# A change to a kernel

A Trainium2 kernel in raw Bass. Each change is traced through the code before it is run; then its result is given, and at the end why.

## The inputs

From the reference program:

~~~python
kernel_name = 'mk_metaformer_d1_conv_nchw512_r2_175e06'
~~~

The reference program's inputs, by name, type and shape:

~~~text
x: float32 [2, 256, 32, 32]
L0_conv_q_w1: float32 [128, 256]
L0_conv_q_g1: float32 [128]
L0_conv_q_b1: float32 [128]
L0_conv_q_w2: float32 [128, 128]
L0_conv_q_g2: float32 [128]
L0_conv_q_b2: float32 [128]
L0_conv_k_w1: float32 [128, 512]
L0_conv_k_g1: float32 [128]
L0_conv_k_b1: float32 [128]
L0_conv_k_w2: float32 [128, 128]
L0_conv_k_g2: float32 [128]
L0_conv_k_b2: float32 [128]
L0_conv_v_w: float32 [128, 512]
L0_conv_v_g: float32 [128]
L0_conv_v_b: float32 [128]
L0_conv_o_w: float32 [256, 128]
L0_conv_o_g: float32 [256]
L0_conv_o_b: float32 [256]
L0_ffn_Wg: float32 [256, 8]
L0_ffn_W1: float32 [8, 256, 1024]
L0_ffn_b1: float32 [8, 1024]
L0_ffn_W2: float32 [8, 1024, 256]
L0_ffn_b2: float32 [8, 256]
~~~

## The kernel

This version passes the check below. Parts that the changes do not touch are left out, as marked.

~~~python
from contextlib import ExitStack
import concourse.bass as bass
from concourse import mybir
F32 = mybir.dt.float32
F32R = mybir.dt.float32r
I32 = mybir.dt.int32
U32 = mybir.dt.uint32
ALU = mybir.AluOpType
ACT = mybir.ActivationFunctionType
AX = mybir.AxisListType
P = 128
B, C, N = 2, 256, 1024
TC = 128
KC = C // P
TOK = B * N
NBLK = TOK // P
UNIT = 512
UNITS = TOK // UNIT
BLKU = UNIT // P
E, H = 8, 1024
HJ = H // P
MBLK = TOK // P
LEAST = 2
BLOCKS = 2 * TOK // P + LEAST * E
TMAX = BLOCKS // 2
WIDE = 3
TILE = WIDE * P
TILES = TMAX + 3
SLOTS = TILES * WIDE
HALF = NBLK // 2
ROW = C + E
RING = 4
WCOLS = KC * H + HJ * C
PIECE = WCOLS // HJ
SCALE = float(TC) ** -0.5
CHAN_EPS, TOK_EPS, GATE_EPS = 1e-6, 1e-5, 1e-6
def metaformer_kernel(nc, x_tok_d, q1_d, q2_d, k1_d, k2_d, v_d, o_d, aff_d, og_d, ob_d,
                      wg_d, w1_d, b1_d, w2_d, b2_d, out_d):
    ctx = ExitStack()
    with ctx:
        def sb(name, shape, dt=F32, stack=ctx):
            return stack.enter_context(nc.sbuf_tensor(name, shape, dt))
        def sem(name):
            return ctx.enter_context(nc.semaphore(name))
        xs_d = nc.dram_tensor("xn_rows", (TOK, ROW), F32, kind="Internal").ap()
# ... lines 46 to 66 left out
        aff = sb("aff", [P, 10])
        w_g = sb("w_g", [P, KC, E])
        b1t = sb("b1t", [P, E * HJ])
        x1 = sb("x1", [P, NBLK, C])
        xn2 = sb("xn2", [P, NBLK, ROW])
        w_raw0 = sb("w_raw0", [P, WCOLS])
        with ExitStack() as s:
            xt2 = sb("xt2", [P, NBLK, KC, P], stack=s)
        w_raw = [w_raw0, sb("w_raw1", [P, WCOLS])]
        with ExitStack() as s:
            x_cn = sb("x_cn", [P, KC, TOK], stack=s)
            expx = [sb(f"expx{i}", [P, N], stack=s) for i in range(2)]
# ... lines 79 to 92 left out
            pt_hi = [sb(f"pt_hi{i}", [P, N // P, UNIT], F32R, s) for i in range(2)]
            pt_lo = [sb(f"pt_lo{i}", [P, N // P, UNIT], F32R, s) for i in range(2)]
        s_w = ctx.enter_context(ExitStack())
        w_hi = [sb(f"w_hi{i}", [P, WCOLS], F32R, s_w) for i in range(2)]
        w_lo = [sb(f"w_lo{i}", [P, WCOLS], F32R, s_w) for i in range(2)]
        with ExitStack() as s:
            qk = [[sb(f"{n}{b}", [P, N], F32R, s) for n in ("q_hi", "q_lo", "k_hi", "k_lo")] for b in range(B)]
            vt = [[sb(f"{n}{b}", [P, N // P, TC], F32R, s) for n in ("vt_hi", "vt_lo")] for b in range(B)]
# ... lines 101 to 106 left out
        h_hi = sb("h_hi", [P, HJ, TILE], F32R, s_t)
        h_lo = sb("h_lo", [P, HJ, TILE], F32R, s_t)
        x_hi = sb("x_hi", [P, KC, TILE], F32R, s_t)
        x_lo = sb("x_lo", [P, KC, TILE], F32R, s_t)
        b2b = sb("b2b", [P, E * C], stack=s_t)
        sb("pad", [P, 4 * TOK + 2 * NBLK * TC + 2 * N - (RING + 2 * HJ + 2 * KC) * TILE - E * C], stack=s_t)
        score_next = sb("score_next", [P, WIDE, E])
        score = sb("score", [P, WIDE, E])
# ... lines 115 to 123 left out
        y_sum = sb("y_sum", [P, WIDE, C], stack=s_y2)
        y_out = sb("y_out", [P, WIDE, C], stack=s_y2)
# ... lines 126 to 164 left out
        before = sb("before", [P, 2, E + 1])
# ... lines 166 to 172 left out
        flags = sb("flags", [1, E])
        bounds = sb("bounds", [1, 2, E], I32)
# ... lines 175 to 189 left out
        banks = ctx.enter_context(nc.psum_tensor("banks", [P, 8, 512], F32))
        x_loaded = [sem(f"x_loaded{u}") for u in range(UNITS)]
        wq_loaded = sem("wq_loaded")
        conv_loaded = sem("conv_loaded")
        bias_loaded = sem("bias_loaded")
        w_loaded = [sem(f"w_loaded{i}") for i in range(2)]
        consts_made = sem("consts_made")
        ones_made = sem("ones_made")
        pool_step = sem("pool_step")
# ... lines 199 to 257 left out
        bounds_ready = sem("bounds_ready")
# ... lines 259 to 261 left out
        x_gathered = sem("x_gathered")
# ... lines 263 to 268 left out
        gelu_done = sem("gelu_done")
# ... lines 270 to 275 left out
        y_added = sem("y_added")
# ... lines 277 to 280 left out
        whi_done = sem("whi_done")
        w_split = sem("w_split")
        block = ctx.enter_context(nc.Block())
        PROJ = ([(kind, b + i) for b in (0, 2) for kind in ("q1", "q2") for i in range(2)]
                + [(kind, b + i) for b in (0, 2) for kind, i in
                   (("k1", 0), ("v", 0), ("k1", 1), ("v", 1), ("k2", 0), ("k2", 1))])
        AT = {item: n for n, item in enumerate(PROJ)}
        GROUPS = NBLK // BLKU
        CTX_BANK = [6, 6, 6, 0]
        O_BANK = [7, 7, 7, 7, 1, 2, 3, 1]
        XT_BANK = [7, 7, 7, 5, 6, 7, 0, 5]
        LG_BANK, RANK_BANK, INV_BANK, TABLE_BANK = (4, 3), (2, 1), 6, 7
        TURN_BANK = [4, 6, 4, 6]
        DVE_NORMS = 2
        POOL_HOTS = 6
        O_STEP = [9, 10, 14, 15]
        def expert_bounds(eng, e):
            word = eng.value_load(bounds[0:1, 0, e:e + 1], min_val=4, max_val=4 * TMAX + 3)
            return word // 4, word % 4 // 2, word % 2
        def load_expert(sp, e):
            raw = w_raw[e % 2]
            sp.dma_start(raw[:, 0:KC * H].rearrange("p (k h) -> p k h", k=KC),
                         w1_d[e].rearrange("(k p) h -> p k h", p=P)).then_inc(w_loaded[e % 2], 16)
            sp.dma_start(raw[:, KC * H:].rearrange("p (j d) -> p j d", j=HJ),
                         w2_d[e].rearrange("(j p) d -> p j d", p=P)).then_inc(w_loaded[e % 2], 16)
        @block.sync
        def _(sp):
            def load_rows(u):
                sp.dma_start(x1[:, u * BLKU:(u + 1) * BLKU, :],
                             x_tok_d[u * UNIT:(u + 1) * UNIT, :].rearrange("(p j) c -> p j c", j=BLKU)
                             ).then_inc(x_loaded[u], 16)
            load_rows(0)
            load_rows(1)
            sp.dma_start(w_q1[:, :, :], q1_d.rearrange("(k p) o -> p k o", p=P)).then_inc(wq_loaded, 16)
            load_rows(2)
            load_rows(3)
            sp.dma_start(w_q2[:, :], q2_d).then_inc(wq_loaded, 16)
            sp.dma_start(aff[:, :], aff_d).then_inc(wq_loaded, 16)
            for dst, src in ((w_k1, k1_d), (w_v, v_d), (w_g, wg_d)):
                sp.dma_start(dst[:, :, :], src.rearrange("(k p) o -> p k o", p=P)).then_inc(conv_loaded, 16)
            for dst, src in ((w_k2, k2_d), (w_o, o_d),
                             (og, og_d.partition_broadcast(P)), (ob, ob_d.partition_broadcast(P))):
                sp.dma_start(dst[:, :], src).then_inc(conv_loaded, 16)
            sp.dma_start(b1t[:, :], b1_d).then_inc(bias_loaded, 16)
            load_expert(sp, 0)
            sp.wait_ge(pv_ready, GROUPS)
            sp.dma_start(b2b[:, :], b2_d.partition_broadcast(P)).then_inc(bias_loaded, 16)
            def store_rows(half):
                sp.wait_ge(xn2_ready, (4, 12)[half])
                sp.wait_ge(xn2_more, 4)
                sp.wait_ge(scores_ready, half + 1)
                sp.dma_start(xs_d[half * HALF * P:(half + 1) * HALF * P, :]
                             .rearrange("(u p j) c -> p u (j c)", p=P, j=BLKU),
                             xn2[:, half * HALF:(half + 1) * HALF, :].rearrange("p (u j) c -> p u (j c)", j=BLKU)
                             ).then_inc(xs_stored, 16)
            store_rows(0)
            sp.wait_ge(x1_ready, NBLK)
            sp.dma_start(out_d[0:TOK, :].rearrange("(u p j) c -> p u (j c)", p=P, j=BLKU),
                         x1[:, :, :].rearrange("p (u j) c -> p u (j c)", j=BLKU)).then_inc(x1_stored, 16)
            store_rows(1)
            sp.wait_ge(lg_ready, NBLK // 2)
            load_expert(sp, 1)
            for e in range(2, E):
                sp.wait_ge(w_split, HJ * (e - 1))
                if e == 2:
                    sp.wait_ge(x_gathered, 16 * WIDE)
                load_expert(sp, e)
        @block.gpsimd
        def _(pool):
            pool.memset(ident[:, :], 0.0).then_inc(pool_step, 1)
            pool.memset(below[:, :], -1.0).then_inc(pool_step, 1)
# ... lines 352 to 378 left out
            def row_norm(u):
                pool.wait_ge(rstd_ready, u + 1)
                for i in range(u * BLKU + DVE_NORMS, (u + 1) * BLKU):
                    pool.tensor_scalar(xn2[:, i, 0:C], x1[:, i, :], mv1[:, i, 0:1], rstd1[:, i:i + 1],
                                       ALU.subtract, ALU.mult).then_inc(normed_more, 1)
# ... lines 384 to 388 left out
            def then(ins):
                steps[0] += 1
                ins.then_inc(newton_step, 1)
                pool.wait_ge(newton_step, steps[0])
# ... lines 393 to 402 left out
            def token_norm(g):
                pool.wait_ge(nmr_ready, g + 1)
                for i in range(g * BLKU + 2, (g + 1) * BLKU):
                    pool.tensor_scalar(xn2[:, i, 0:C], x1[:, i, :], rstd_i[:, i:i + 1].bitcast(F32), nmr[:, i:i + 1],
                                       ALU.mult, ALU.add).then_inc(xn2_more, 1)
            def expert_scores(half):
                pool.wait_ge(norm_ready, half + 1)
                then(pool.tensor_tensor(topg[:, :, :], topp[:, :, :].rearrange("p i k -> p k i"),
                                        g2[:, :].unsqueeze(1).broadcast_to([P, 2, HALF]), ALU.mult))
                then(pool.tensor_tensor(scored[:, :, :, :], hot_e[:, :, :, :],
                                        topg[:, :, :].unsqueeze(3).broadcast_to([P, 2, HALF, E]), ALU.mult))
                pool.tensor_tensor(xn2[:, half * HALF:(half + 1) * HALF, C:], scored[:, 0, :, :], scored[:, 1, :, :],
                                   ALU.add).then_inc(scores_ready, 1)
            def w_low(k):
                c = slice(k * PIECE, (k + 1) * PIECE)
                pool.wait_ge(whi_done, k + 1)
                pool.tensor_tensor(w_lo[0][:, c], w_raw[0][:, c], w_hi[0][:, c].bitcast(F32),
                                   ALU.subtract).then_inc(w_split, 1)
            def row_hots(half):
                pool.wait_ge(rq_ready, half + 1)
                if half:
                    pool.wait_ge(inv_ready, half)
                for i in range(POOL_HOTS):
                    pool.tensor_scalar(hot_r[:, 0, i, :], iota_r[:, :], rf[:, 0, i:i + 1], None, ALU.is_equal
                                       ).then_inc(hot_r_ready, 1)
# ... lines 428 to 441 left out
            def gather(n):
                pool.tensor_copy(idx_in[:, :], row_in[:, bass.ds(n, 1), :].rearrange("p a w -> p (a w)")
                                 ).then_inc(idx_in_set, 1)
                pool.wait_ge(idx_in_set, n + 1)
                pool.sem_inc(gathers_begun, 1)
                for i in range(WIDE):
                    pool.indirect_dma_start(xg[:, i, :], None, xs_d,
                                            bass.IndirectOffsetOnAxis(ap=idx_in[:, i:i + 1], axis=0)
                                            ).then_inc(x_gathered, 16)
            def keep_scores(n):
                pool.wait_ge(x_gathered, (n + 1) * (16 * WIDE))
                pool.sem_inc(scores_begun, 1)
                pool.tensor_copy(score_next[:, :, :], xg[:, :, C:]).then_inc(scores_kept, 1)
            def move_scores(n):
                pool.wait_ge(scores_kept, n + 1)
                pool.sem_inc(scores_begun, 1)
                pool.tensor_copy(score[:, :, :], score_next[:, :, :]).then_inc(scores_moved, 1)
            pool.wait_ge(slots_ready, 1)
            pool.wait_ge(xs_stored, 32)
            gather(0)
            pool.wait_ge(bounds_ready, 2)
            t0, odd0 = 0, 0
            keep_scores(0)
            move_scores(0)
            pool.wait_ge(xg_turned, 1)
            gather(1)
            pool.wait_ge(slots_ready, 2)
            pool.wait_ge(x1_stored, 16)
            def tile(t, e, block, width):
                pool.wait_ge(scores_moved, t + 1)
                keep_scores(t + 1)
                pool.wait_ge(scores_kept, t + 2)
                pool.wait_ge(xg_turned, t + 2)
                gather(t + 2)
                pool.wait_ge(y_added, block * 16 + 16)
                pool.tensor_copy(idx_out[:, :], row_out[:, bass.ds(t, 1), :].rearrange("p a w -> p (a w)")
                                 ).then_inc(idx_out_set, 1)
                pool.wait_ge(idx_out_set, t + 1)
                pool.sem_inc(y_free, 1)
                pool.wait_ge(y_weighted, t + 2)
                pool.sem_inc(adds_begun, 1)
                for i in range(width):
                    pool.indirect_dma_start(out_d, bass.IndirectOffsetOnAxis(ap=idx_out[:, i:i + 1], axis=0),
                                            y_out[:, i, :], None, compute_op=ALU.add).then_inc(y_added, 16)
                move_scores(t + 1)
            for e in range(E):
                t1, odd, more = expert_bounds(pool, e)
                odd1 = pool.value_load(bounds[0:1, 1, e:e + 1], min_val=0, max_val=E)
                with pool.If(odd):
                    tile(t0, e, t0 * 2 + odd0, WIDE)
                with pool.Else():
                    tile(t0, e, t0 * 2 + odd0, 2)
                with pool.If(more):
                    with pool.Fori(t0 + 1, t1) as t:
                        tile(t, e, t * 2 + odd1, 2)
                t0 = t1
                odd0 = odd1
            pool.wait_ge(y_added, t1 * 32 + odd1 * 16 + 16)
            pool.wait_ge(x_gathered, (t1 + 2) * (16 * WIDE))
        @block.scalar
        def _(act):
            act.wait_ge(consts_made, 13)
            act.activation(warm[:, :], eps_c[:, :], ACT.Sqrt)
            def root(u):
                act.wait_ge(var_ready, BLKU * (u + 1))
                act.activation(rstd1[:, u * BLKU:(u + 1) * BLKU], mv1[:, u * BLKU:(u + 1) * BLKU, 1], ACT.Sqrt,
                               bias=eps_c[:, :]).then_inc(std_ready, 1)
            def channels(u):
                act.wait_ge(xn_turned, u + 1)
                act.activation(x_cn[:, :, u * UNIT:(u + 1) * UNIT], banks[:, TURN_BANK[u]:TURN_BANK[u] + 2, :],
                               ACT.Copy).then_inc(xcn_ready, 1)
            def take(kind, u):
                n = AT[kind, u]
# ... lines 515 to 528 left out
            def vt_high(u):
                act.wait_ge(vt_ready, u + 1)
                act.activation(vt[u // 2][0][:, u % 2 * BLKU:(u % 2 + 1) * BLKU, :],
                               banks[:, 5 + u % 2, :].rearrange("p (i c) -> p i c", i=BLKU), ACT.Copy
                               ).then_inc(vt_hi_done, 1)
            def global_exp(b):
                act.wait_ge(gmax_ready, b + 1)
                for k in range(KC):
                    if b:
                        act.wait_ge(gvec_ready, b)
                    act.activation(expx[k][:, :], x_cn[:, k, b * N:(b + 1) * N],
                                   ACT.Exp, bias=gmax[:, b, k:k + 1], accum_out=gsum[:, b, k:k + 1]
                                   ).then_inc(gexp_ready, 1)
# ... lines 542 to 566 left out
            def exp_row(r):
                act.wait_ge(rmax_ready, r + 1)
                if r >= 2:
                    act.wait_ge(t_ready, 2 * (r - 1))
                act.activation(prob[r % 2][:, :].rearrange("p (h m) -> p h m", h=2),
                               banks[:, 2 * (r % 2):2 * (r % 2) + 2, :], ACT.Exp, bias=rneg[:, r:r + 1], scale=SCALE,
                               accum_out=rsum[:, r:r + 1]).then_inc(exp_done, 1)
            def pt_high(r, h):
                g, i = divmod(r, BLKU)
                act.wait_ge(t_ready, 2 * r + h + 1)
                if g >= 2:
                    act.wait_ge(pv_ready, g - 1)
                act.activation(pt_hi[g % 2][:, 4 * h:4 * h + 4, i * P:(i + 1) * P],
                               banks[:, 4 + h, :].rearrange("p (m n) -> p m n", m=4), ACT.Copy
                               ).then_inc(pt_hi_done, 1)
            act.wait_ge(k_split, UNITS)
            def ctx_high(g):
                act.wait_ge(pv_ready, g + 1)
                if g:
                    act.wait_ge(o_ready, 2 * g)
                act.activation(ctx_hi[:, :], banks[:, CTX_BANK[g], :], ACT.Copy).then_inc(ctx_hi_done, 1)
            def token_norm(g):
                act.wait_ge(nmr_ready, g + 1)
                for i in range(g * BLKU, (g + 1) * BLKU if g >= 2 else g * BLKU + 2):
                    act.activation(xn2[:, i, 0:C], x1[:, i, :], ACT.Identity, bias=nmr[:, i:i + 1],
                                   scale=rstd_i[:, i:i + 1].bitcast(F32)).then_inc(xn2_ready, 1)
            def xt_copy(i):
                act.wait_ge(xt_ready, i + 1)
                act.activation(xt2[:, 2 * i:2 * i + 2, :, :],
                               banks[:, XT_BANK[i], :].rearrange("p (i k n) -> p i k n", i=2, k=KC), ACT.Copy
                               ).then_inc(xt_copied, 1)
            def gate_exp(half):
                act.wait_ge(shifted, 2 * half + 2)
                if half:
                    act.wait_ge(norm_ready, half)
                act.activation(gate[:, :, :], low[:, :, :], ACT.Exp).then_inc(expd, 1)
            def w_high(k):
                act.wait_ge(pv_ready, GROUPS)
                act.wait_ge(w_loaded[0], 32)
                c = slice(k * PIECE, (k + 1) * PIECE)
                act.activation(w_hi[0][:, c], w_raw[0][:, c], ACT.Copy).then_inc(whi_done, 1)
            def row_hots(half):
                act.wait_ge(r_neg_ready, half + 1)
                if half:
                    act.wait_ge(inv_ready, half)
                for i in range(HALF):
                    n = half * HALF + i
                    if n >= 2:
                        act.wait_ge(hot_r_more, n - 1)
                    act.activation(apart[:, n % 2, :], iota_r[:, :], ACT.Abs, bias=r_neg[:, i:i + 1]
                                   ).then_inc(r_apart, 1)
                    if i:
                        act.wait_ge(r_apart, n)
                        act.activation(hot_r[:, 1, i - 1, :], apart[:, (n - 1) % 2, :], ACT.Relu, bias=ones[:, 0:1],
                                       scale=-1.0).then_inc(hot_r_more, 1)
                act.wait_ge(r_apart, (half + 1) * HALF)
                act.activation(hot_r[:, 1, HALF - 1, :], apart[:, (HALF - 1) % 2, :], ACT.Relu, bias=ones[:, 0:1],
                               scale=-1.0).then_inc(hot_r_more, 1)
# ... lines 625 to 656 left out
            act.wait_ge(inv_ready, 2)
            act.activation(slot_t[:, :], banks[:, INV_BANK, 0:P], ACT.Copy).then_inc(inv_taken, 1)
            act.activation(warm[:, :], eps_c[:, :], ACT.Gelu)
            def x_high(n):
                act.wait_ge(xg_turned, n + 1)
                act.activation(x_hi[:, :, :], banks[:, 6:8, 0:TILE], ACT.Copy
                               ).then_inc(xhi_done, 1)
            def tile(t, e, width, split):
                w = width * P
                for j in range(HJ):
                    act.wait_ge(l1_ready, t * HJ + (j + 1))
                    act.wait_ge(h_split, t * HJ + (j + 1))
                    bias = b1t[:, e * HJ + j:e * HJ + j + 1]
                    act.activation(h_raw[j % RING][:, 0:w], banks[:, j % RING, 0:w], ACT.Gelu, bias=bias)
                    act.wait_ge(l2_done, t * HJ + (j + 1))
                    act.activation(h_hi[:, j, 0:w], banks[:, j % RING, 0:w], ACT.Gelu, bias=bias
                                   ).then_inc(gelu_done, 1)
                    if split and e + 1 < E:
                        if j == 0:
                            act.wait_ge(w_loaded[(e + 1) % 2], 32 * ((e + 1) // 2 + 1))
                            act.wait_ge(l2_done, t * HJ + HJ)
                        c = slice(j * PIECE, (j + 1) * PIECE)
                        if j == HJ - 1:
                            x_high(t + 1)
                        act.activation(w_hi[(e + 1) % 2][:, c], w_raw[(e + 1) % 2][:, c], ACT.Copy
                                       ).then_inc(whi_done, 1)
                if not (split and e + 1 < E):
                    x_high(t + 1)
            act.sem_inc(gelu_done, RING)
            act.wait_ge(bounds_ready, 2)
            experts = [expert_bounds(act, e) for e in range(E)]
            t0 = 0
            x_high(0)
            act.wait_ge(bias_loaded, 32)
            for e in range(E):
                t1, odd, more = experts[e]
                with act.If(odd):
                    tile(t0, e, WIDE, True)
                with act.Else():
                    tile(t0, e, 2, True)
                with act.If(more):
                    with act.Fori(t0 + 1, t1) as t:
                        tile(t, e, 2, False)
                t0 = t1
        @block.vector
        def _(dve):
            steps = [0]
            def then(ins):
                steps[0] += 1
                ins.then_inc(dve_step, 1)
                dve.wait_ge(dve_step, steps[0])
# ... lines 708 to 716 left out
            def row_stats(u):
                dve.wait_ge(x_loaded[u], 16)
                for i in range(u * BLKU, (u + 1) * BLKU):
                    dve.bn_stats(bst1[:, i, :], x1[:, i, :]).then_inc(dve_step, 1)
                steps[0] += BLKU
                for n, i in enumerate(range(u * BLKU, (u + 1) * BLKU)):
                    dve.wait_ge(dve_step, steps[0] - BLKU + n + 1)
                    dve.bn_aggr(mv1[:, i, :], bst1[:, i, :]).then_inc(var_ready, 1)
# ... lines 725 to 732 left out
            def global_max(b):
                dve.wait_ge(xcn_ready, 2 * b + 2)
                then(dve.tensor_reduce(gmax[:, b, :], x_cn[:, :, b * N:(b + 1) * N], AX.X, ALU.max))
                dve.tensor_scalar(gmax[:, b, :], gmax[:, b, :], -1.0, None, ALU.mult).then_inc(gmax_ready, 1)
# ... lines 737 to 744 left out
            def global_bias(b):
                dve.wait_ge(gproj_ready, b + 1)
                dve.tensor_scalar(kbias[:, b:b + 1], banks[:, 4, 2 * b:2 * b + 1], aff[:, 4:5], aff[:, 5:6],
                                  ALU.mult, ALU.add).then_inc(dve_step, 1)
                dve.tensor_scalar(vbias[:, b:b + 1], banks[:, 4, 2 * b + 1:2 * b + 2], aff[:, 8:9], aff[:, 9:10],
                                  ALU.mult, ALU.add).then_inc(gbias_ready, 1)
                steps[0] += 1
            def split(kind, u, raw, done):
                hi, lo = qk[u // 2][0:2] if kind == "q2" else qk[u // 2][2:4]
                dve.wait_ge(proj_out, AT[kind, u] + 1)
                c = slice(u % 2 * UNIT, (u % 2 + 1) * UNIT)
                then(dve.tensor_copy(hi[:, c], raw[u % 2][:, :]))
                dve.tensor_tensor(lo[:, c], raw[u % 2][:, :], hi[:, c].bitcast(F32), ALU.subtract).then_inc(done, 1)
            def vt_low(u):
                dve.wait_ge(vt_hi_done, u + 1)
                c = slice(u % 2 * BLKU, (u % 2 + 1) * BLKU)
                hi, lo = vt[u // 2]
                dve.tensor_tensor(lo[:, c, :], banks[:, 5 + u % 2, :].rearrange("p (i c) -> p i c", i=BLKU),
                                  hi[:, c, :].bitcast(F32), ALU.subtract).then_inc(vt_split, 1)
            def row_max(r):
                dve.wait_ge(s_ready, r + 1)
                then(dve.tensor_reduce(rmax[:, r:r + 1], banks[:, 2 * (r % 2):2 * (r % 2) + 2, :], AX.XY, ALU.max))
                dve.tensor_scalar(rneg[:, r:r + 1], rmax[:, r:r + 1], -SCALE, None, ALU.mult).then_inc(rmax_ready, 1)
# ... lines 768 to 788 left out
            def pt_low(r, h):
                g, i = divmod(r, BLKU)
                dve.wait_ge(pt_hi_done, 2 * r + h + 1)
                c = pt_hi[g % 2][:, 4 * h:4 * h + 4, i * P:(i + 1) * P]
                dve.tensor_tensor(pt_lo[g % 2][:, 4 * h:4 * h + 4, i * P:(i + 1) * P],
                                  banks[:, 4 + h, :].rearrange("p (m n) -> p m n", m=4), c.bitcast(F32),
                                  ALU.subtract).then_inc(pt_split, 1)
# ... lines 796 to 897 left out
            def column_hot(half, n):
                k, i = divmod(n, HALF)
                b = half * HALF + i
                dve.tensor_scalar(hot_q[:, k, i, :], iota_r[:, :], qf[:, k, i:i + 1], token_id[:, b:b + 1],
                                  ALU.is_equal, ALU.mult).then_inc(hot_q_ready, 1)
# ... lines 903 to 911 left out
            def meanwhile(ins, n):
                steps[0] += 1
                ins.then_inc(dve_step, 1)
                column_hot(1, n)
                dve.wait_ge(dve_step, steps[0])
            dve.wait_ge(y_added, 16)
            def context_low(g):
                dve.wait_ge(ctx_hi_done, g + 1)
                dve.tensor_tensor(ctx_lo[:, :], banks[:, CTX_BANK[g], :], ctx_hi[:, :].bitcast(F32),
                                  ALU.subtract).then_inc(ctx_split, 1)
# ... lines 922 to 969 left out
                              ).then_inc(place_ready, 1)
            then(dve.tensor_scalar(many[:, :], parts[0:1, 0, 1:], 1.0, None, ALU.is_gt))
            then(dve.scalar_tensor_tensor(flags[:, :], parts[0:1, 1, 1:], 2.0, many[:, :], ALU.mult, ALU.add))
            dve.scalar_tensor_tensor(bounds[:, 0, :], before[0:1, 0, 1:], 4.0, flags[:, :], ALU.mult, ALU.add
                                     ).then_inc(bounds_ready, 1)
            dve.tensor_copy(bounds[:, 1, :], before[0:1, 1, 1:]).then_inc(bounds_ready, 1)
            dve.wait_ge(table_ready, 1)
            table = banks[:, TABLE_BANK, 0:SLOTS].rearrange("p (t w) -> p t w", w=WIDE)
            dve.tensor_scalar(row_in[:, :, :], table, -1.0, 0.0, ALU.add, ALU.max).then_inc(slots_ready, 1)
            then(dve.scalar_tensor_tensor(empty[:, :, :], table, 0.0, spare_row[:, :, :], ALU.is_equal, ALU.mult))
            dve.scalar_tensor_tensor(row_out[:, :, :], table, -1.0, empty[:, :, :], ALU.add, ALU.add
                                     ).then_inc(slots_ready, 1)
            dve.wait_ge(bounds_ready, 2)
            experts = [expert_bounds(dve, e) for e in range(E)]
            def x_low(n):
                dve.wait_ge(xhi_done, n + 1)
                dve.tensor_tensor(x_lo[:, :, :], banks[:, 6:8, 0:TILE], x_hi[:, :, :].bitcast(F32),
                                  ALU.subtract).then_inc(x_split, 1)
            def tile(t, e, width, split):
                w = width * P
                for j in range(HJ):
                    dve.wait_ge(gelu_done, t * HJ + (j + 1 + RING))
                    dve.wait_ge(l2_done, t * HJ + (j + 1))
                    dve.tensor_tensor(h_lo[:, j, 0:w], h_raw[j % RING][:, 0:w], h_hi[:, j, 0:w].bitcast(F32),
                                      ALU.subtract).then_inc(h_split, 1)
                    if split and e + 1 < E:
                        c = slice(j * PIECE, (j + 1) * PIECE)
                        if j == HJ - 1:
                            x_low(t + 1)
                        dve.wait_ge(whi_done, HJ * (e + 1) + j + 1)
                        dve.tensor_tensor(w_lo[(e + 1) % 2][:, c], w_raw[(e + 1) % 2][:, c],
                                          w_hi[(e + 1) % 2][:, c].bitcast(F32), ALU.subtract).then_inc(w_split, 1)
                if not (split and e + 1 < E):
                    x_low(t + 1)
                dve.wait_ge(l2_done, t * HJ + 2 * HJ)
                dve.wait_ge(y_weighted, t + 1)
                for i in range(width):
                    ins = dve.tensor_tensor(y_sum[:, i, :], banks[:, 4 + i % 2, i // 2 * C:(i // 2 + 1) * C],
                                            b2b[:, e * C:(e + 1) * C], ALU.add)
                ins.then_inc(y_taken, 1)
                dve.wait_ge(y_free, t + 1)
                dve.wait_ge(scores_moved, t + 1)
                dve.wait_ge(y_taken, t + 2)
                for i in range(width):
                    ins = dve.tensor_scalar(y_out[:, i, :], y_sum[:, i, :], score[:, i, e:e + 1], None, ALU.mult)
                ins.then_inc(y_weighted, 1)
            dve.sem_inc(h_split, RING)
            dve.sem_inc(y_taken, 1)
            dve.sem_inc(y_weighted, 1)
            t0 = 0
            x_low(0)
            dve.wait_ge(bias_loaded, 32)
            for e in range(E):
                t1, odd, more = experts[e]
                with dve.If(odd):
                    tile(t0, e, WIDE, True)
                with dve.Else():
                    tile(t0, e, 2, True)
                with dve.If(more):
                    with dve.Fori(t0 + 1, t1) as t:
                        tile(t, e, 2, False)
                t0 = t1
        @block.tensor
        def _(pe):
            def product3(out, a_hi, a_lo, b_hi, b_lo, start, stop):
                pe.matmul(out, a_hi, b_hi, start=start, stop=False)
                pe.matmul(out, a_hi, b_lo, start=False, stop=False)
                return pe.matmul(out, a_lo, b_hi, start=False, stop=stop)
# ... lines 1038 to 1277 left out
            def turn_x(n):
                pe.wait_ge(x_gathered, (n + 1) * (16 * WIDE))
                for i in range(WIDE):
                    for k in range(KC):
                        ins = pe.transpose(banks[:, 6 + k, i * P:(i + 1) * P], xg[:, i, k * P:(k + 1) * P],
                                           ident[:, :])
                ins.then_inc(xg_turned, 1)
            def layer1(t, e, j, width):
                pe.wait_ge(gelu_done, t * HJ + (j + 1))
                w = width * P
                for k in range(KC):
                    c = slice(k * H + j * P, k * H + (j + 1) * P)
                    ins = product3(banks[:, j % RING, 0:w], w_hi[e % 2][:, c], w_lo[e % 2][:, c], x_hi[:, k, 0:w],
                                   x_lo[:, k, 0:w], k == 0, k == KC - 1)
                ins.then_inc(l1_ready, 1)
            def layer2(t, e, j, width):
                pe.wait_ge(h_split, t * HJ + (j + 1 + RING))
                if j == 0:
                    pe.wait_ge(y_taken, t + 1)
                c = slice(KC * H + j * C, KC * H + (j + 1) * C)
                for i in range(width):
                    r = slice(i * P, (i + 1) * P)
                    out = banks[:, 4 + i % 2, i // 2 * C:(i // 2 + 1) * C]
                    pe.matmul(out, h_hi[:, j, r], w_hi[e % 2][:, c], start=j == 0 and i < 2, stop=False,
                              skip_group_check=width == WIDE)
                    pe.matmul(out, h_hi[:, j, r], w_lo[e % 2][:, c], start=False, stop=False,
                              skip_group_check=width == WIDE)
                    ins = pe.matmul(out, h_lo[:, j, r], w_hi[e % 2][:, c], start=False, stop=j == HJ - 1,
                                    skip_group_check=width == WIDE)
                ins.then_inc(l2_done, 1)
            def tile(t, e, width, new):
                pe.wait_ge(x_split, t + 1)
                if new:
                    pe.wait_ge(w_split, HJ * e + HJ // 2)
                for j in range(RING):
                    layer1(t, e, j, width)
                if new:
                    pe.wait_ge(w_split, HJ * (e + 1))
                for j in range(RING, HJ):
                    layer2(t, e, j - RING, width)
                    layer1(t, e, j, width)
                turn_x(t + 1)
                for j in range(HJ - RING, HJ):
                    layer2(t, e, j, width)
            pe.sem_inc(l2_done, HJ)
            pe.wait_ge(slots_ready, 2)
            for _ in range(10):
                pe.matmul(banks[:, 0, 0:P], ones[:, :], ones[:, :], start=True, stop=True)
            pe.wait_ge(bounds_ready, 2)
            t0 = 0
            turn_x(0)
            for _ in range(8):
                pe.matmul(banks[:, 0, 0:P], ones[:, :], ones[:, :], start=True, stop=True)
            for e in range(E):
                t1, odd, more = expert_bounds(pe, e)
                with pe.If(odd):
                    tile(t0, e, WIDE, True)
                with pe.Else():
                    tile(t0, e, 2, True)
                with pe.If(more):
                    with pe.Fori(t0 + 1, t1) as t:
                        tile(t, e, 2, False)
                t0 = t1
def kernel(**inputs):
    import numpy as np
    import concourse.bacc as bacc
    from concourse.bass_utils import run_bass_kernel_spmd
    a = {k.replace("L0_conv_", "").replace("L0_ffn_", ""): np.asarray(v) for k, v in inputs.items()}
    x = a["x"]
    shape = x.shape
    cn = np.ascontiguousarray(x.reshape(B, C, N))
    tok = np.ascontiguousarray(cn.transpose(0, 2, 1).reshape(TOK, C))
    aff = np.stack([a[n] for n in ("q_g1", "q_b1", "q_g2", "q_b2", "k_g1", "k_b1", "k_g2", "k_b2", "v_g", "v_b")],
                   axis=1)
    arrays = dict(
        x_tok=tok, q1=a["q_w1"].T, q2=a["q_w2"].T, k1=a["k_w1"].T, k2=a["k_w2"].T, v=a["v_w"].T,
        o=a["o_w"].T, aff=aff, og=a["o_g"], ob=a["o_b"], wg=a["Wg"], w1=a["W1"],
        b1=a["b1"].reshape(E, HJ, P).transpose(2, 0, 1).reshape(P, E * HJ), w2=a["W2"],
        b2=a["b2"].reshape(E * C))
    arrays = {f"in_{k}": np.ascontiguousarray(v) for k, v in arrays.items()}
    nc = bacc.Bacc("TRN2", target_bir_lowering=False, num_devices=1)
    args = [nc.dram_tensor(k, v.shape, mybir.dt.from_np(v.dtype), kind="ExternalInput").ap()
            for k, v in arrays.items()]
    out = nc.dram_tensor("out_rows", (TOK + TILE, C), F32, kind="ExternalOutput").ap()
    metaformer_kernel(nc, *args, out)
    rows = run_bass_kernel_spmd(nc, [arrays], core_ids=[0]).results[0]["out_rows"][:TOK]
    return np.ascontiguousarray(rows.reshape(B, N, C).transpose(0, 2, 1)).reshape(shape)
~~~

## The check

Each version is built for the chip and then run in the instruction-level simulator with its race detector on. The run must end, and the outputs must be finite and agree with the reference within bounds. A version can fail by a data race, a semaphore race, a deadlock, NaN or inf, wrong values, a read of memory that it has not written, or a refusal by the build. The simulator fills memory that was never written with NaN and refuses most reads of bytes that still belong to an earlier tile.

## Change 1, to the kernel above

~~~diff
--- before.py
+++ after.py
@@ -67,12 +67,13 @@
         aff = sb("aff", [P, 10])
         w_g = sb("w_g", [P, KC, E])
         b1t = sb("b1t", [P, E * HJ])
+        b1e = sb("b1e", [P, HJ])
         x1 = sb("x1", [P, NBLK, C])
         xn2 = sb("xn2", [P, NBLK, ROW])
-        w_raw0 = sb("w_raw0", [P, WCOLS])
         with ExitStack() as s:
+            sb("w_raw_even", [P, WCOLS], stack=s)
             xt2 = sb("xt2", [P, NBLK, KC, P], stack=s)
-        w_raw = [w_raw0, sb("w_raw1", [P, WCOLS])]
+        w_raw = sb("w_raw", [P, 2, WCOLS])
         with ExitStack() as s:
             x_cn = sb("x_cn", [P, KC, TOK], stack=s)
             expx = [sb(f"expx{i}", [P, N], stack=s) for i in range(2)]
@@ -93,8 +94,8 @@
             pt_hi = [sb(f"pt_hi{i}", [P, N // P, UNIT], F32R, s) for i in range(2)]
             pt_lo = [sb(f"pt_lo{i}", [P, N // P, UNIT], F32R, s) for i in range(2)]
         s_w = ctx.enter_context(ExitStack())
-        w_hi = [sb(f"w_hi{i}", [P, WCOLS], F32R, s_w) for i in range(2)]
-        w_lo = [sb(f"w_lo{i}", [P, WCOLS], F32R, s_w) for i in range(2)]
+        w_hi = sb("w_hi", [P, 2, WCOLS], F32R, s_w)
+        w_lo = sb("w_lo", [P, 2, WCOLS], F32R, s_w)
         with ExitStack() as s:
             qk = [[sb(f"{n}{b}", [P, N], F32R, s) for n in ("q_hi", "q_lo", "k_hi", "k_lo")] for b in range(B)]
             vt = [[sb(f"{n}{b}", [P, N // P, TC], F32R, s) for n in ("vt_hi", "vt_lo")] for b in range(B)]
@@ -192,7 +193,9 @@
         wq_loaded = sem("wq_loaded")
         conv_loaded = sem("conv_loaded")
         bias_loaded = sem("bias_loaded")
-        w_loaded = [sem(f"w_loaded{i}") for i in range(2)]
+        b1_ready = sem("b1_ready")
+        w_loaded = sem("w_loaded")
+        splits_begun = sem("splits_begun")
         consts_made = sem("consts_made")
         ones_made = sem("ones_made")
         pool_step = sem("pool_step")
@@ -295,14 +298,17 @@
         POOL_HOTS = 6
         O_STEP = [9, 10, 14, 15]
         def expert_bounds(eng, e):
-            word = eng.value_load(bounds[0:1, 0, e:e + 1], min_val=4, max_val=4 * TMAX + 3)
-            return word // 4, word % 4 // 2, word % 2
+            word = eng.value_load(bounds[0:1, 0, bass.ds(e, 1)], min_val=4, max_val=132 * TMAX + 3)
+            why = "VectorE counts at most TMAX tiles"
+            first = nc.s_assert_within(word // 128, 0, TMAX - 1, skip_runtime_bounds_check_because=why)
+            after = nc.s_assert_within(word % 128 // 4, 1, TMAX, skip_runtime_bounds_check_because=why)
+            return first, after, word % 4 // 2, word % 2
         def load_expert(sp, e):
-            raw = w_raw[e % 2]
+            raw = w_raw[:, e % 2, :]
             sp.dma_start(raw[:, 0:KC * H].rearrange("p (k h) -> p k h", k=KC),
-                         w1_d[e].rearrange("(k p) h -> p k h", p=P)).then_inc(w_loaded[e % 2], 16)
+                         w1_d[e].rearrange("(k p) h -> p k h", p=P)).then_inc(w_loaded, 16)
             sp.dma_start(raw[:, KC * H:].rearrange("p (j d) -> p j d", j=HJ),
-                         w2_d[e].rearrange("(j p) d -> p j d", p=P)).then_inc(w_loaded[e % 2], 16)
+                         w2_d[e].rearrange("(j p) d -> p j d", p=P)).then_inc(w_loaded, 16)
         @block.sync
         def _(sp):
             def load_rows(u):
@@ -345,6 +351,8 @@
                 if e == 2:
                     sp.wait_ge(x_gathered, 16 * WIDE)
                 load_expert(sp, e)
+            sp.wait_ge(w_split, HJ * (E - 1))
+            sp.sem_inc(w_loaded, 32)
         @block.gpsimd
         def _(pool):
             pool.memset(ident[:, :], 0.0).then_inc(pool_step, 1)
@@ -416,7 +424,7 @@
             def w_low(k):
                 c = slice(k * PIECE, (k + 1) * PIECE)
                 pool.wait_ge(whi_done, k + 1)
-                pool.tensor_tensor(w_lo[0][:, c], w_raw[0][:, c], w_hi[0][:, c].bitcast(F32),
+                pool.tensor_tensor(w_lo[:, 0, c], w_raw[:, 0, c], w_hi[:, 0, c].bitcast(F32),
                                    ALU.subtract).then_inc(w_split, 1)
             def row_hots(half):
                 pool.wait_ge(rq_ready, half + 1)
@@ -460,7 +468,6 @@
             pool.wait_ge(xs_stored, 32)
             gather(0)
             pool.wait_ge(bounds_ready, 2)
-            t0, odd0 = 0, 0
             keep_scores(0)
             move_scores(0)
             pool.wait_ge(xg_turned, 1)
@@ -484,9 +491,10 @@
                     pool.indirect_dma_start(out_d, bass.IndirectOffsetOnAxis(ap=idx_out[:, i:i + 1], axis=0),
                                             y_out[:, i, :], None, compute_op=ALU.add).then_inc(y_added, 16)
                 move_scores(t + 1)
-            for e in range(E):
-                t1, odd, more = expert_bounds(pool, e)
-                odd1 = pool.value_load(bounds[0:1, 1, e:e + 1], min_val=0, max_val=E)
+            with pool.Fori(0, E) as e:
+                t0, t1, odd, more = expert_bounds(pool, e)
+                wides = pool.value_load(bounds[0:1, 1, bass.ds(e, 1)], min_val=0, max_val=17 * E)
+                odd0, odd1 = wides // 16, wides % 16
                 with pool.If(odd):
                     tile(t0, e, t0 * 2 + odd0, WIDE)
                 with pool.Else():
@@ -494,10 +502,10 @@
                 with pool.If(more):
                     with pool.Fori(t0 + 1, t1) as t:
                         tile(t, e, t * 2 + odd1, 2)
-                t0 = t1
-                odd0 = odd1
-            pool.wait_ge(y_added, t1 * 32 + odd1 * 16 + 16)
-            pool.wait_ge(x_gathered, (t1 + 2) * (16 * WIDE))
+            last = expert_bounds(pool, E - 1)[1]
+            wide = pool.value_load(bounds[0:1, 1, E - 1:E], min_val=0, max_val=17 * E) % 16
+            pool.wait_ge(y_added, last * 32 + wide * 16 + 16)
+            pool.wait_ge(x_gathered, (last + 2) * (16 * WIDE))
         @block.scalar
         def _(act):
             act.wait_ge(consts_made, 13)
@@ -602,9 +610,9 @@
                 act.activation(gate[:, :, :], low[:, :, :], ACT.Exp).then_inc(expd, 1)
             def w_high(k):
                 act.wait_ge(pv_ready, GROUPS)
-                act.wait_ge(w_loaded[0], 32)
+                act.wait_ge(w_loaded, 32)
                 c = slice(k * PIECE, (k + 1) * PIECE)
-                act.activation(w_hi[0][:, c], w_raw[0][:, c], ACT.Copy).then_inc(whi_done, 1)
+                act.activation(w_hi[:, 0, c], w_raw[:, 0, c], ACT.Copy).then_inc(whi_done, 1)
             def row_hots(half):
                 act.wait_ge(r_neg_ready, half + 1)
                 if half:
@@ -666,30 +674,32 @@
                 for j in range(HJ):
                     act.wait_ge(l1_ready, t * HJ + (j + 1))
                     act.wait_ge(h_split, t * HJ + (j + 1))
-                    bias = b1t[:, e * HJ + j:e * HJ + j + 1]
+                    bias = b1e[:, j:j + 1]
                     act.activation(h_raw[j % RING][:, 0:w], banks[:, j % RING, 0:w], ACT.Gelu, bias=bias)
                     act.wait_ge(l2_done, t * HJ + (j + 1))
                     act.activation(h_hi[:, j, 0:w], banks[:, j % RING, 0:w], ACT.Gelu, bias=bias
                                    ).then_inc(gelu_done, 1)
-                    if split and e + 1 < E:
+                    if split:
                         if j == 0:
-                            act.wait_ge(w_loaded[(e + 1) % 2], 32 * ((e + 1) // 2 + 1))
+                            act.wait_ge(w_loaded, e * 32 + 64)
                             act.wait_ge(l2_done, t * HJ + HJ)
+                            act.sem_inc(splits_begun, 1)
                         c = slice(j * PIECE, (j + 1) * PIECE)
                         if j == HJ - 1:
                             x_high(t + 1)
-                        act.activation(w_hi[(e + 1) % 2][:, c], w_raw[(e + 1) % 2][:, c], ACT.Copy
-                                       ).then_inc(whi_done, 1)
-                if not (split and e + 1 < E):
+                        to = bass.ds((e + 1) % 2, 1)
+                        act.activation(w_hi[:, to, c].rearrange("p a c -> p (a c)"),
+                                       w_raw[:, to, c].rearrange("p a c -> p (a c)"), ACT.Copy).then_inc(whi_done, 1)
+                if not split:
                     x_high(t + 1)
             act.sem_inc(gelu_done, RING)
             act.wait_ge(bounds_ready, 2)
-            experts = [expert_bounds(act, e) for e in range(E)]
-            t0 = 0
             x_high(0)
             act.wait_ge(bias_loaded, 32)
-            for e in range(E):
-                t1, odd, more = experts[e]
+            with nc.Fori(0, E, engines=[act.engine], head_slot={act.engine: 0}) as e:
+                t0, t1, odd, more = expert_bounds(act, e)
+                act.activation(b1e[:, :], b1t[:, bass.ds(e * HJ, HJ)], ACT.Copy).then_inc(b1_ready, 1)
+                act.wait_ge(b1_ready, e + 1)
                 with act.If(odd):
                     tile(t0, e, WIDE, True)
                 with act.Else():
@@ -697,7 +707,6 @@
                 with act.If(more):
                     with act.Fori(t0 + 1, t1) as t:
                         tile(t, e, 2, False)
-                t0 = t1
         @block.vector
         def _(dve):
             steps = [0]
@@ -970,9 +979,11 @@
                               ).then_inc(place_ready, 1)
             then(dve.tensor_scalar(many[:, :], parts[0:1, 0, 1:], 1.0, None, ALU.is_gt))
             then(dve.scalar_tensor_tensor(flags[:, :], parts[0:1, 1, 1:], 2.0, many[:, :], ALU.mult, ALU.add))
-            dve.scalar_tensor_tensor(bounds[:, 0, :], before[0:1, 0, 1:], 4.0, flags[:, :], ALU.mult, ALU.add
+            then(dve.scalar_tensor_tensor(flags[:, :], before[0:1, 0, 1:], 4.0, flags[:, :], ALU.mult, ALU.add))
+            dve.scalar_tensor_tensor(bounds[:, 0, :], before[0:1, 0, 0:E], 128.0, flags[:, :], ALU.mult, ALU.add
                                      ).then_inc(bounds_ready, 1)
-            dve.tensor_copy(bounds[:, 1, :], before[0:1, 1, 1:]).then_inc(bounds_ready, 1)
+            dve.scalar_tensor_tensor(bounds[:, 1, :], before[0:1, 1, 0:E], 16.0, before[0:1, 1, 1:], ALU.mult, ALU.add
+                                     ).then_inc(bounds_ready, 1)
             dve.wait_ge(table_ready, 1)
             table = banks[:, TABLE_BANK, 0:SLOTS].rearrange("p (t w) -> p t w", w=WIDE)
             dve.tensor_scalar(row_in[:, :, :], table, -1.0, 0.0, ALU.add, ALU.max).then_inc(slots_ready, 1)
@@ -980,7 +991,6 @@
             dve.scalar_tensor_tensor(row_out[:, :, :], table, -1.0, empty[:, :, :], ALU.add, ALU.add
                                      ).then_inc(slots_ready, 1)
             dve.wait_ge(bounds_ready, 2)
-            experts = [expert_bounds(dve, e) for e in range(E)]
             def x_low(n):
                 dve.wait_ge(xhi_done, n + 1)
                 dve.tensor_tensor(x_lo[:, :, :], banks[:, 6:8, 0:TILE], x_hi[:, :, :].bitcast(F32),
@@ -992,35 +1002,37 @@
                     dve.wait_ge(l2_done, t * HJ + (j + 1))
                     dve.tensor_tensor(h_lo[:, j, 0:w], h_raw[j % RING][:, 0:w], h_hi[:, j, 0:w].bitcast(F32),
                                       ALU.subtract).then_inc(h_split, 1)
-                    if split and e + 1 < E:
+                    if split:
                         c = slice(j * PIECE, (j + 1) * PIECE)
                         if j == HJ - 1:
                             x_low(t + 1)
-                        dve.wait_ge(whi_done, HJ * (e + 1) + j + 1)
-                        dve.tensor_tensor(w_lo[(e + 1) % 2][:, c], w_raw[(e + 1) % 2][:, c],
-                                          w_hi[(e + 1) % 2][:, c].bitcast(F32), ALU.subtract).then_inc(w_split, 1)
-                if not (split and e + 1 < E):
+                        dve.wait_ge(whi_done, HJ * e + (HJ + j + 1))
+                        to = bass.ds((e + 1) % 2, 1)
+                        dve.tensor_tensor(w_lo[:, to, c].rearrange("p a c -> p (a c)"),
+                                          w_raw[:, to, c].rearrange("p a c -> p (a c)"),
+                                          w_hi[:, to, c].rearrange("p a c -> p (a c)").bitcast(F32),
+                                          ALU.subtract).then_inc(w_split, 1)
+                if not split:
                     x_low(t + 1)
                 dve.wait_ge(l2_done, t * HJ + 2 * HJ)
                 dve.wait_ge(y_weighted, t + 1)
                 for i in range(width):
                     ins = dve.tensor_tensor(y_sum[:, i, :], banks[:, 4 + i % 2, i // 2 * C:(i // 2 + 1) * C],
-                                            b2b[:, e * C:(e + 1) * C], ALU.add)
+                                            b2b[:, bass.ds(e * C, C)], ALU.add)
                 ins.then_inc(y_taken, 1)
                 dve.wait_ge(y_free, t + 1)
                 dve.wait_ge(scores_moved, t + 1)
                 dve.wait_ge(y_taken, t + 2)
                 for i in range(width):
-                    ins = dve.tensor_scalar(y_out[:, i, :], y_sum[:, i, :], score[:, i, e:e + 1], None, ALU.mult)
+                    ins = dve.tensor_scalar(y_out[:, i, :], y_sum[:, i, :], score[:, i, bass.ds(e, 1)], None, ALU.mult)
                 ins.then_inc(y_weighted, 1)
             dve.sem_inc(h_split, RING)
             dve.sem_inc(y_taken, 1)
             dve.sem_inc(y_weighted, 1)
-            t0 = 0
             x_low(0)
             dve.wait_ge(bias_loaded, 32)
-            for e in range(E):
-                t1, odd, more = experts[e]
+            with nc.Fori(0, E, engines=[dve.engine], head_slot={dve.engine: 0}) as e:
+                t0, t1, odd, more = expert_bounds(dve, e)
                 with dve.If(odd):
                     tile(t0, e, WIDE, True)
                 with dve.Else():
@@ -1028,7 +1040,6 @@
                 with dve.If(more):
                     with dve.Fori(t0 + 1, t1) as t:
                         tile(t, e, 2, False)
-                t0 = t1
         @block.tensor
         def _(pe):
             def product3(out, a_hi, a_lo, b_hi, b_lo, start, stop):
@@ -1282,15 +1293,15 @@
                         ins = pe.transpose(banks[:, 6 + k, i * P:(i + 1) * P], xg[:, i, k * P:(k + 1) * P],
                                            ident[:, :])
                 ins.then_inc(xg_turned, 1)
-            def layer1(t, e, j, width):
+            def layer1(t, odd, j, width):
                 pe.wait_ge(gelu_done, t * HJ + (j + 1))
                 w = width * P
                 for k in range(KC):
                     c = slice(k * H + j * P, k * H + (j + 1) * P)
-                    ins = product3(banks[:, j % RING, 0:w], w_hi[e % 2][:, c], w_lo[e % 2][:, c], x_hi[:, k, 0:w],
+                    ins = product3(banks[:, j % RING, 0:w], w_hi[:, odd, c], w_lo[:, odd, c], x_hi[:, k, 0:w],
                                    x_lo[:, k, 0:w], k == 0, k == KC - 1)
                 ins.then_inc(l1_ready, 1)
-            def layer2(t, e, j, width):
+            def layer2(t, odd, j, width):
                 pe.wait_ge(h_split, t * HJ + (j + 1 + RING))
                 if j == 0:
                     pe.wait_ge(y_taken, t + 1)
@@ -1298,46 +1309,46 @@
                 for i in range(width):
                     r = slice(i * P, (i + 1) * P)
                     out = banks[:, 4 + i % 2, i // 2 * C:(i // 2 + 1) * C]
-                    pe.matmul(out, h_hi[:, j, r], w_hi[e % 2][:, c], start=j == 0 and i < 2, stop=False,
+                    pe.matmul(out, h_hi[:, j, r], w_hi[:, odd, c], start=j == 0 and i < 2, stop=False,
                               skip_group_check=width == WIDE)
-                    pe.matmul(out, h_hi[:, j, r], w_lo[e % 2][:, c], start=False, stop=False,
+                    pe.matmul(out, h_hi[:, j, r], w_lo[:, odd, c], start=False, stop=False,
                               skip_group_check=width == WIDE)
-                    ins = pe.matmul(out, h_lo[:, j, r], w_hi[e % 2][:, c], start=False, stop=j == HJ - 1,
+                    ins = pe.matmul(out, h_lo[:, j, r], w_hi[:, odd, c], start=False, stop=j == HJ - 1,
                                     skip_group_check=width == WIDE)
                 ins.then_inc(l2_done, 1)
-            def tile(t, e, width, new):
+            def tile(t, e, odd, width, new):
                 pe.wait_ge(x_split, t + 1)
                 if new:
                     pe.wait_ge(w_split, HJ * e + HJ // 2)
                 for j in range(RING):
-                    layer1(t, e, j, width)
+                    layer1(t, odd, j, width)
                 if new:
-                    pe.wait_ge(w_split, HJ * (e + 1))
+                    pe.wait_ge(w_split, HJ * e + HJ)
                 for j in range(RING, HJ):
-                    layer2(t, e, j - RING, width)
-                    layer1(t, e, j, width)
+                    layer2(t, odd, j - RING, width)
+                    layer1(t, odd, j, width)
                 turn_x(t + 1)
                 for j in range(HJ - RING, HJ):
-                    layer2(t, e, j, width)
+                    layer2(t, odd, j, width)
             pe.sem_inc(l2_done, HJ)
             pe.wait_ge(slots_ready, 2)
             for _ in range(10):
                 pe.matmul(banks[:, 0, 0:P], ones[:, :], ones[:, :], start=True, stop=True)
             pe.wait_ge(bounds_ready, 2)
-            t0 = 0
             turn_x(0)
             for _ in range(8):
                 pe.matmul(banks[:, 0, 0:P], ones[:, :], ones[:, :], start=True, stop=True)
-            for e in range(E):
-                t1, odd, more = expert_bounds(pe, e)
-                with pe.If(odd):
-                    tile(t0, e, WIDE, True)
-                with pe.Else():
-                    tile(t0, e, 2, True)
-                with pe.If(more):
-                    with pe.Fori(t0 + 1, t1) as t:
-                        tile(t, e, 2, False)
-                t0 = t1
+            with pe.Fori(0, E // 2) as pair:
+                for n in range(2):
+                    e = pair * 2 + n
+                    t0, t1, odd, more = expert_bounds(pe, e)
+                    with pe.If(odd):
+                        tile(t0, e, n, WIDE, True)
+                    with pe.Else():
+                        tile(t0, e, n, 2, True)
+                    with pe.If(more):
+                        with pe.Fori(t0 + 1, t1) as t:
+                            tile(t, e, n, 2, False)
 def kernel(**inputs):
     import numpy as np
     import concourse.bacc as bacc
~~~

### Trace

**Step 1. Hunks in order.**
- `b1e` [P, HJ] is added, 32 bytes per partition.
- `w_raw0` becomes the placeholder `w_raw_even`, inside the scope that holds `xt2`. `w_raw` [P, 2, WCOLS] follows that scope.
- `w_hi` and `w_lo` each become one [P, 2, WCOLS] buffer.
- The pair `w_loaded[0..1]` becomes one `w_loaded`. `b1_ready` and `splits_begun` are new.
- `expert_bounds` unpacks first, after, odd and more from one word. `load_expert` increments the single `w_loaded`.
- SP ends with `sp.wait_ge(w_split, HJ * (E - 1))` and `sp.sem_inc(w_loaded, 32)`.
- `w_low` and `w_high` take index 0 of the joined buffers.
- The Pool loop becomes `Fori(0, E)`, with `wides` packing two odd counts; its final waits use `last` and `wide`.
- The ScalarE tile reads `b1e`, splits for every `e`, and waits `w_loaded` at `e * 32 + 64`.
- VectorE packs `bounds` with factors 128 and 16, and its tile indexes by register. PE loops over pairs with static parity `n`.

**Step 2. Addresses.** WCOLS = 2·1024 + 8·256 = 4096 floats, 16 KiB. `xt2` is 16·2·128 = 4096 floats, also 16 KiB. `w_raw_even` takes the bytes of the old `w_raw0`, and `xt2` lies above it. After the scope, `w_raw[:, 0, :]` lands on the placeholder and `w_raw[:, 1, :]` on `xt2`, as `w_raw1` did. `load_expert(sp, 1)` still follows `sp.wait_ge(lg_ready, NBLK // 2)`. The order w_hi0, w_hi1, w_lo0, w_lo1 is kept. Growth is 32 bytes, and the total cannot be formed from the printed lines.

**Step 3. Packed words.** BLOCKS = 32 + 16 = 48, so TMAX = 24. The low part is at most 24·4 + 3 = 99, below 128, and `word % 128 // 4` recovers the end tile. The maximum is 23·128 + 99 = 3043, under 132·24 + 3 = 3171. `wides` is at most 8·16 + 8 = 136 = 17·E; `// 16` and `% 16` separate it. All values are far below 2^24, so fp32 arithmetic is exact. The new reads are column 0 of `before[0:1, 0, 0:E]` and of `before[0:1, 1, 0:E]`; their writer is in left-out lines, and nothing is assumed of it. The second write to `flags` sits inside `then`, so the read that follows waits for it.

**Step 4. Is `b1e` written before use?** ScalarE copies `b1t[:, bass.ds(e * HJ, HJ)]` into `b1e`, increments `b1_ready`, then runs `act.wait_ge(b1_ready, e + 1)`. At e = 0 the wait is 1, at e = 7 it is 8. `bias_loaded` 32 precedes the loop. The overwrite at e + 1 follows the earlier Gelu reads on the same engine, whose queue is strict FIFO. Moreover, each tile's last Gelu increments `gelu_done` and later ScalarE work comes after it, including `x_high`, which waits on PE progress. The read after write is closed by the `b1_ready` wait.

**Step 5. Split counts.** Expert 0's split gives `whi_done` = `w_split` = 8. At loop e the first tile raises each to 8(e + 2). VectorE waits `HJ * e + (HJ + j + 1)`: e = 0, j = 0 gives 9; e = 3, j = 7 gives 40; e = 7, j = 7 gives 72. All are reachable. PE waits 8e + 4 and 8e + 8, satisfied by expert e's split. The write of `w_hi[:, (e+1)%2]` follows `act.wait_ge(l2_done, t * HJ + HJ)`; with PE's initial 8, that value means tile t − 1 has finished, so expert e − 1's weights are free. At e = 7 the extra split rewrites parity 0 from already loaded expert 6 data, and no later tile reads it.

**Step 6. Does a value of the shared `w_loaded` identify a particular load?** Each load adds two DMA increments of 16. Loads 0..7 total 256.
- ScalarE at e = 0 waits for 0·32 + 64 = 64, intending loads 0 and 1.
- SP issues load 1 and then, at loop e = 2, waits `w_split` ≥ 8 and `x_gathered` ≥ 48 before issuing load 2.
- `w_split` = 8 says only that expert 0 was split. `x_gathered` concerns Pool's gathers. Neither says load 1 has landed.
- ScalarE reaches its wait for 64 only after `l1_ready` 1 and its own Gelus, so nothing holds load 2 back until that wait passes.

Loads 1 and 2 can therefore be in flight together on one semaphore. With load 0 at 32, partial increments from load 1 plus partial increments from load 2 can make 64. The Trainium skill's DMA page states this case: completion is not FIFO per issuing engine, and with two DMAs in flight on one semaphore a count can be filled by the later one's early completions. It adds that an HWDGE DMA using fewer than 16 engines has its remaining increments written at once.

In the passing code load 1 counted on `w_loaded[1]` and load 2 on `w_loaded[0]`. Load 3, the next on `w_loaded[1]`, was issued after `w_split` 16, which follows the wait on load 1. That separation is gone.

**Step 7. Middle trip and last.** At e = 3 ScalarE waits for 160, meaning loads 0 to 4. Load 5 is issued once `w_split` reaches 8·4 = 32, which is expert 3's split, done during e = 2. Load 5 can thus increment before the wait for 160 is met, while load 4 is in flight. The same overlap recurs on each trip.

At e = 6 the wait is 6·32 + 64 = 256, loads 0 to 7. SP issues load 7 after `w_split` 48, waits for 56 (expert 6's split, during e = 5), then runs `sp.sem_inc(w_loaded, 32)`. No SP line waits for load 7 to land. Loads 0 to 6 supply 224, and 224 + 32 = 256 meets the wait with no byte of load 7 required. This holds even if loads on one queue were taken as completing in order, since the SP increment does not wait on the DMA. At e = 7 the wait is 288 = 256 + 32, which needs every increment.

**Step 8. Does `splits_begun` close it?** `act.sem_inc(splits_begun, 1)` comes after the `w_loaded` wait, as a marker that the wait has passed. No printed line waits on `splits_begun`; SP's loop waits on `w_split` and `x_gathered` only. SP is printed whole, so the issue of load e + 2 and the final `sem_inc` are not held behind the matching wait.

**Step 9. First wait, and remaining places.** `w_high` waits for 32, while load 1 follows `lg_ready` 8. The calls to `w_high` are in left-out lines, so that order is not judged. PE's static parity `n` matches `e % 2` because `e = pair * 2 + n`. Pool's last waits use expert 7's end tile and odd count, the values that `t1` and `odd1` held. Register-valued waits and slices already appear in the passing code through `t` and `bass.ds`.

**Step 10. Weighing.** Addresses, packed bounds and split counts hold. The fault is that waits on `w_loaded` can be met by different increments: the next load's at 64 through 224, and SP's own at 256. Stale weights would be a consequence on unlucky timing only. The unordered increments are present on every schedule and are met first at the wait for 64. The forecast is a semaphore race report.

Verdict before the run: it fails with a semaphore race (chance of passing: 10 in 100).

### Result

The version failed with a semaphore race.

~~~text
SemaphoreRace: Activation (I-1044) waits for semaphore $108 w_loaded >= 64, which can be met by SP (I-82) (incremented it to 48), SP (I-83) (incremented it to 64) and also by SP (I-86) (incremented it to 80), SP (I-87) (incremented it to 96): on hardware the wait may pass after either.
~~~

## Trying a fix

Steps 6 to 8 found this fault. The message's I-82 and I-83 are load 1 (48, 64) and I-86 and I-87 load 2 (80, 96). SP must await `splits_begun` before each load from 2 on, and before its final increment of 32.

~~~diff
--- before.py
+++ after.py
@@ -349,8 +349,9 @@
             for e in range(2, E):
                 sp.wait_ge(w_split, HJ * (e - 1))
+                sp.wait_ge(splits_begun, e - 1)
                 if e == 2:
                     sp.wait_ge(x_gathered, 16 * WIDE)
                 load_expert(sp, e)
-            sp.wait_ge(w_split, HJ * (E - 1))
+            sp.wait_ge(splits_begun, E - 1)
             sp.sem_inc(w_loaded, 32)
         @block.gpsimd
~~~

Load e now follows ScalarE's wait for 32e, which counts loads 0 to e - 1; the last increment follows the wait for 256. No cycle arises, because `splits_begun` e - 1 needs only loads already issued. Remaining risks are the wait for 32 against load 1, whose calls are left out, and the reuse of `b1e` on ScalarE without a semaphore. A pass is the likelier outcome. Chance of passing: 82 in 100.

The patched version failed with a data race.

~~~text
RaceCondition: Single-core race (core 0)
WRITE(b1e) without proper synchronization with prior op READ(b1e) which is Activation instruction #207, but this WRITE is only synchronized with Activation instructions through #205.
Prior Instruction I-1374 : ACT Activation wait:S[l2_done]>=R[Activation_tmp_1368] out=[dt.float32r@h_hi_set+1536:[[3072, 128], [1, 256]]] in=[dt.float32@banks_set:[[4096, 128], [1, 256]], dt.float32@b1e_set+4:[[8, 128], [1, 1]], 1, 0] func=ActivationFunctionType.Gelu  update:S[gelu_done]++1
Current Instruction I-1023 : ACT Activation out=[dt.float32@b1e_set:[[8, 128], [1, 8]]] in=[dt.float32@b1t_set:R[Activation_tmp_1021][[64, 128], [1, 8]], 0, 1, 0] func=ActivationFunctionType.Copy  update:S[b1_ready]++1
~~~

### A second try, on top of the first

The run no longer names `w_loaded`; this second fault, which step 4 dismissed by queue order, now shows. I-1374, #207, is the `h_hi` Gelu of j = 4: both offsets fit in elements, as 1536 = 4·384, and `b1e` is at 4. I-1023 is the next expert's copy into `b1e`, known to follow only #205. `x_high(t + 1)` waits for `turn_x(t + 1)`, which follows `layer1` of j = 7; that waits for `gelu_done` 8t + 8, and with RING = 4 counted ahead this proves only j = 0 to 3. Gelus 4 to 7 remain open. The change added this reused buffer without a wait. Before tile t0, the full count is 8·t0 + 4, so ScalarE must await that before the copy.

~~~diff
--- before.py
+++ after.py
@@ -700,4 +700,5 @@
             with nc.Fori(0, E, engines=[act.engine], head_slot={act.engine: 0}) as e:
                 t0, t1, odd, more = expert_bounds(act, e)
+                act.wait_ge(gelu_done, t0 * HJ + RING)
                 act.activation(b1e[:, :], b1t[:, bass.ds(e * HJ, HJ)], ACT.Copy).then_inc(b1_ready, 1)
                 act.wait_ge(b1_ready, e + 1)
~~~

The wait is met only when every Gelu of the tiles before t0 has completed, so all reads of the old `b1e` precede the copy. At e = 0 it asks for 4, already given by `act.sem_inc(gelu_done, RING)`. Every counted increment is issued earlier on ScalarE and later ones follow the wait, so neither a deadlock nor a semaphore race is expected. A third hidden fault in the register-indexed loops remains possible. Chance of passing: 85 in 100.

The patched version passed the check.

The patch removes both reports and keeps the shared count; the pass (not run on a chip) does not show that both new SP waits are needed, and no message named the final increment. Since `act.sem_inc(splits_begun, 1)` also follows a wait on `l2_done`, SP orders more than the count needs. The `w_loaded` wait by itself already keeps load e from being in flight beside load e - 1. "SP must await `splits_begun`" is too strong: anything ordered after the matching `w_loaded` wait, or after the increments that it counts, such as SP's own wait for 32e on `w_loaded`, would do. That the new wait on `gelu_done` asks for 4 at e = 0 rests on column 0 of `before`, whose writer is left out.

## Why change 1 failed

For a wait for at least a count, an increment that it did not count is safe if it is ordered after the wait, or after the increments that the wait counted. The Trainium skill's DMA page gives the danger: DMAs in flight on one semaphore can fill each other's count, so a chip could split weights that have not landed. Before the change, two semaphores by parity kept neighbouring loads apart, and the next load on either followed a split that had waited for the earlier one.

The second fault has another rule: the check asks for a completed wait or an explicit drain between a ScalarE instruction's read and a later ScalarE instruction's write of the same bytes, though both are on one engine. Before the change, the Gelus read `b1t` in place, and the expert loop wrote no bias. The Trainium skill calls ScalarE's queue strict FIFO, so wrong values on a chip do not follow from this report alone, and the wait before the copy may do no more than satisfy the check.

The trace in hindsight. The forecast of a semaphore race was right, and step 6 decided it. Step 7's second case, SP's own increment meeting the wait for 256 without load 7, is real in the code but no message named it; the patched version orders it after ScalarE's wait. Step 4 is wrong in holding the overwrite of `b1e` closed: neither queue order nor the PE progress behind `x_high` satisfied the check, as the first try's run showed. Step 3 left the writer of `before` column 0, and step 9 the calls to `w_high`, to left-out lines.

To carry over. When per-buffer DMA semaphores are merged into one running count, check that each later load, and each plain increment, is ordered after the wait on the earlier loads or after their full count; progress with an older buffer does not show that. When a loop reuses a small buffer, look for a wait or an explicit drain that covers its last reads, even on one engine.
